# A change to a kernel

A Trainium2 kernel in raw Bass. Each change is traced through the code before it is run; then its result is given, and at the end why.

## The inputs

From the reference program:

~~~python
kernel_name = 'mk_vit_tower_cls_d4_tok_img256_r4_d806f5'
~~~

The reference program's inputs, by name, type and shape:

~~~text
x: float32 [8, 1, 1024, 64]
cls_tok: float32 [1, 1, 64]
L0_tok_d_gamma_batched: float32 [1024, 1024]
L0_tok_Wq: float32 [64, 64]
L0_tok_bq: float32 [64]
L0_tok_Wk: float32 [64, 64]
L0_tok_bk: float32 [64]
L0_tok_Wv: float32 [64, 64]
L0_tok_bv: float32 [64]
L0_tok_Wo: float32 [64, 64]
L0_tok_bo: float32 [64]
L0_tok_prelu_a: float32 []
L0_attn_Wq: float32 [64, 256]
L0_attn_Wkv: float32 [64, 512]
L0_attn_Wout: float32 [256, 64]
L0_attn_bout: float32 [64]
L0_attn_Wg: float32 [64, 256]
L0_attn_bg: float32 [256]
L0_attn_lq1: float32 [16]
L0_attn_lk1: float32 [16]
L0_attn_lq2: float32 [16]
L0_attn_lk2: float32 [16]
L0_attn_ln_gamma: float32 [32]
L0_attn_ln_beta: float32 [32]
L0_ffn_attention_mask: float32 [8, 1, 1, 1024]
L0_ffn_wr: float32 [64, 1]
L0_ffn_br: float32 [1]
L0_ffn_w1: float32 [64, 256]
L0_ffn_b1: float32 [256]
L0_ffn_w2: float32 [256, 64]
L0_ffn_b2: float32 [64]
L1_attn_Wq_comp: float32 [64, 64]
L1_attn_Wkv_comp: float32 [64, 64]
L1_attn_Wqc: float32 [64, 48]
L1_attn_Wqr: float32 [64, 16]
L1_attn_Wkc: float32 [64, 48]
L1_attn_Wkr: float32 [64, 16]
L1_attn_Wv: float32 [64, 64]
L1_ffn_weight: float32 [1, 8, 64, 64]
L1_ffn_proj_w: float32 [8, 64]
L1_ffn_proj_b: float32 [8]
L1_ffn_scale: float32 [1, 1, 64]
L2_attn_qkv_w: float32 [64, 192]
L2_attn_qkv_b: float32 [192]
L2_attn_proj_w: float32 [64, 64]
L2_attn_proj_b: float32 [64]
L2_attn_rpb_table: float32 [127, 8]
L2_ffn_Wg: float32 [64, 8]
L2_ffn_bg: float32 [8]
L2_ffn_W1: float32 [8, 64, 256]
L2_ffn_b1: float32 [8, 256]
L2_ffn_W2: float32 [8, 256, 64]
L2_ffn_b2: float32 [8, 64]
L3_attn_Wq: float32 [64, 64]
L3_attn_Wk: float32 [64, 64]
L3_attn_Wv: float32 [64, 64]
L3_ffn_ln1_w: float32 [64]
L3_ffn_ln2_w: float32 [64]
L3_ffn_wq: float32 [64, 64]
L3_ffn_wk: float32 [32, 64]
L3_ffn_wv: float32 [32, 64]
L3_ffn_wo: float32 [64, 64]
L3_ffn_router_w: float32 [8, 64]
L3_ffn_w1: float32 [8, 170, 64]
L3_ffn_w2: float32 [8, 64, 170]
L3_ffn_w3: float32 [8, 170, 64]
~~~

## The kernel

This version passes the check below. Parts that the changes do not touch are left out, as marked.

~~~python
import math
from contextlib import ExitStack, contextmanager
import concourse.bass as bass
from concourse import mybir
B, T0, D = 8, 1024, 64
T = T0 + 1
PT, NT = 114, 9
TP = PT * NT
NC, CW = 3, 342
TPB = 8
LAMBDA_INIT = 0.8 - 0.6 * math.exp(-0.3)
CAPACITY = T // 2 - 1
# ... lines 13 to 18 left out
def build(nc, A, scratch, out, stop_after=LAST):
    fp32, bf16 = mybir.dt.float32, mybir.dt.bfloat16
    ALU, ACT, AX = mybir.AluOpType, mybir.ActivationFunctionType, mybir.AxisListType
# ... lines 22 to 24 left out
    def sb(name, shape, dt=fp32):
        return stack.enter_context(nc.sbuf_tensor(name, shape, dt))
    @contextmanager
    def step(*names):
        used = pool_sems[0:len(names)]
        with nc.Block() as block:
            yield (block, *used)
        nc.all_engine_barrier(sems_to_clear=range(used[0].num, used[-1].num + 1))
    def chain(eng, sem):
        count = [0]
        def link(ins):
            count[0] += 1
            ins.then_inc(sem, 1)
            eng.wait_ge(sem, count[0])
        return link
    with stack:
        PS = stack.enter_context(nc.psum_tensor("PS", [128, 8, 512], fp32))
        ident = sb("ident", [128, 128])
        ident_bf = sb("ident_bf", [128, 128], bf16)
        flip = sb("flip", [PT, PT])
        mask_q = sb("mask_q", [PT, CW], bf16)
# ... lines 46 to 52 stand in the diff
        ones_row = sb("ones_row", [1, PT])
        real_row = sb("real_row", [PT, 1])
        split1 = sb("split1", [24, 1])
        split2 = sb("split2", [24, 1])
        gammaT = sb("gammaT", [128, 8, T0])
        bias_q = sb("bias_q", [PT, 2, 8, RPB])
# ... lines 59 to 65 stand in the diff
                           ("lk", 64), ("lks", 64), ("lv", 64), ("gWq", 64), ("gWk", 64), ("gWv", 64), ("fq", 64),
                           ("fqs", 64), ("fk", 32), ("fks", 32), ("fv", 32), ("fo", 64), ("router", 8)):
            W[name] = sb("w_" + name, [64, cols])
# ... lines 69 to 75 left out
        prelu = sb("prelu", [64, 1])
        bscale = sb("bscale", [64, 1])
# ... lines 78 to 84 stand in the diff
        stat = sb("stat", [PT, 4, 72])
        xT = sb("xT", [65, TP])
        FA = sb("FA", [128, 2, TP])
        FB = sb("FB", [128, 2, TP])
        parts = sb("parts", [128, 3, 2 * TP], bf16)
        pair_buffers = [(sb("q_pair0", [128, 2, TP], bf16), sb("k_pair0", [128, 2, TP], bf16)),
# ... lines 91 to 93 left out
        P = sb("P", [128, 4, TP])
# ... lines 95 to 100 left out
        partmax = sb("partmax", [PT, 2 * 4 * 3 * NC])
        mparts = sb("mparts", [12, 6, PT], bf16)
        wd = sb("wd", [PT, 8, NT])
        stat_rows = sb("stat_rows", [12, 2, PT])
# ... lines 105 to 110 stand in the diff
        tmp_pair = tuple(tmp[:, :, :].rearrange("p t n -> p (t n)").bitcast(bf16)[:, 2 * TP * s:2 * TP * s + 2 * TP].rearrange("p (u n) -> p u n", u=2) for s in (0, 1))
        wide_tiles = [rows[0:PT, CW * n:CW * n + CW] for rows, count in (
            (P[:, :, :].rearrange("p a n -> p (a n)"), 12), (gates[:, :, :].rearrange("p t n -> p (t n)"), 6),
            (tmp[:, :, :].rearrange("p t n -> p (t n)"), 6)) for n in range(count)]
        q114, k114 = att_rows[:, 0:TP], att_rows[:, TP:2 * TP]
        scr_qa, scr_ka, scr_qb, scr_kb, scr_qc, scr_kc, scr_t, scr_w = scratch
        def bcast(ap, n):
            return ap.unsqueeze(2).to_broadcast([ap.shape[0], ap.shape[1], n])
        loads = [(W["t" + n][0:64, half:half + 64], A["L0_tok_" + n]) for n in ("Wq", "Wk") for half in (0, 64)]
        loads += [(W["tW" + n][64:65, half:half + 64], A["L0_tok_b" + n]) for n in "qk" for half in (0, 64)]
        loads += [
                 (W["tWv"][0:64, :], A["L0_tok_Wv"]), (W["tWv"][64:65, :], A["L0_tok_bv"]),
                 (W["tWo"][0:64, :], A["L0_tok_Wo"]), (W["tWo"][64:65, :], A["L0_tok_bo"]),
# ... lines 124 to 130 stand in the diff
                 (W["cq"][:, :], A["L1_attn_Wq_comp"]), (W["ckv"][:, :], A["L1_attn_Wkv_comp"]),
                 (W["lq"][:, 0:48], A["L1_attn_Wqc"]), (W["lq"][:, 48:64], A["L1_attn_Wqr"]),
# ... lines 133 to 151 left out
        with step("weights_loaded", "zeroed", "made") as (block, weights_loaded, zeroed, made):
            @block.sync
            def _(sp):
                for dst, src in loads:
                    sp.dma_start(dst, src).then_inc(weights_loaded, 16)
                sp.wait_ge(weights_loaded, 16 * len(loads))
            @block.gpsimd
            def _(pool):
                cleared = [(t, 0.0) for t in (wsign, ident, ident_bf, flip, mask_q, mask_k, mask_diag, mask_cols, select_o)]
# ... lines 161 to 166 left out
                def where(ap, compare, fill, base, pattern, channel):
                    link(nc.gpsimd.affine_select(out=ap, in_=ap, compare_op=compare, fill=fill, base=base,
                                                 pattern=pattern, channel_multiplier=channel))
                for m in (ident, ident_bf):
                    where(m[:, :], ALU.not_equal, 1.0, 0, [[-1, 128]], 1)
                where(flip[:, :], ALU.not_equal, 1.0, 1 - PT, [[1, PT]], 1)
                where(mask_q[:, :], ALU.is_ge, NEG, 0, [[-1, CW]], 1)
                where(mask_k[:, :], ALU.is_ge, NEG, PT - CW, [[1, CW]], -1)
                where(mask_cols[:, :], ALU.is_gt, -1e10, 0, [[-1, TP]], 1)
# ... lines 176 to 182 stand in the diff
                link(nc.gpsimd.memset(select_o[0:64, 62:63], 1.0))
                link(nc.gpsimd.memset(select_o[64:128, 63:64], 1.0))
        with step("made", "raised", "loaded", "stored") as (block, made, raised, loaded, stored):
            table = FA[0:8, 0, 0:384]
# ... lines 187 to 189 left out
            def _(sp):
                sp.dma_start(raw[:, 0:RPB], A["rpbT"]).then_inc(loaded, 16)
                sp.dma_start(raw[:, RPB:2 * RPB], A["rpbT_flipped"]).then_inc(loaded, 16)
                sp.wait_ge(made, 11)
                sp.dma_start(scr_t[0], table).then_inc(stored, 16)
                sp.dma_start(scr_t[1], flipped).then_inc(stored, 16)
                sp.wait_ge(stored, 32)
            @block.vector
            def _(dve):
# ... lines 199 to 206 left out
                link(nc.vector.tensor_scalar(flipped[:, 227:227 + RPB], raw[:, RPB:2 * RPB], raw[:, RPB - 1:RPB], None, ALU.subtract))
                link(nc.vector.tensor_scalar_mul(ln_g[:, :], ln_g[:, :], 1.0 - LAMBDA_INIT))
# ... lines 209 to 215 stand in the diff
                    link(nc.vector.tensor_scalar_add(lam[:, n:n + 1], lam[:, 4:5], -LAMBDA_INIT))
                    link(nc.vector.memset(lam[:, n - 1:n], 1.0))
                heads = W["aWv"][:, :].rearrange("p (h n) -> p h n", n=32)
                link(nc.vector.reduce_sum(stat[0:64, 0, 0:8], heads, AX.X))
# ... lines 220 to 222 left out
            def _(act):
                act.wait_ge(made, 4)
                nc.scalar.activation(lam[:, 2:4], lam[:, 0:2], ACT.Exp).then_inc(raised, 1)
        with step("loaded", "split") as (block, loaded, split):
            whole = FB[0:24, :, :].rearrange("p a n -> p (a n)")
            @block.sync
            def _(sp):
                for half in range(2):
                    for part in range(3):
                        sp.dma_start(P[8 * part:8 * part + 8, half, 0:1024], A["L1_ffn_weightT"][:, 2048 * half:2048 * half + 1024]).then_inc(loaded, 16)
                        sp.dma_start(FA[8 * part:8 * part + 8, half, 0:1024], A["L1_ffn_weightT"][:, 2048 * half + 1024:2048 * half + 2048]).then_inc(loaded, 16)
# ... lines 234 to 241 left out
            def _(dve):
                dve.wait_ge(loaded, 16 * (12 + 32))
                link = chain(dve, split)
                for q, buf in enumerate((P[0:24, 0, 0:1024], FA[0:24, 0, 0:1024], P[0:24, 1, 0:1024], FA[0:24, 1, 0:1024])):
                    dst = wsign[0:24, 1024 * q:1024 * q + 1024]
                    work = FB[0:24, 0, 0:1024]
# ... lines 248 to 256 left out
            def _(sp):
                for t in range(8):
                    if t >= 2:
                        sp.wait_ge(transposed, t - 1)
                    sp.dma_start(P[:, t % 2, 0:T0], A["L0_tok_d_gamma_batched"][128 * t:128 * t + 128, :]).then_inc(loaded[t % 2], 16)
# ... lines 262 to 273 left out
            def _(act):
                act.wait_ge(b1_turned, 1)
                nc.scalar.activation(b1_cols[:, :], PS[:, 7, 0:18], ACT.Copy).then_inc(b1_turned, 1)
                for t in range(8):
                    act.wait_ge(transposed, t + 1)
                    nc.scalar.activation(gammaT[:, :, 128 * t:128 * t + 128].rearrange("p (a s) n -> p a s n", a=2),
                                         PS[:, 2 * (t % 2):2 * (t % 2) + 2, :].rearrange("p a (s n) -> p a s n", n=128),
                                         ACT.Copy).then_inc(copied, 1)
# ... lines 282 to 290 left out
        def token_banks(width, terms, consume):
            per = min(512 // width, NT)
# ... lines 293 to 303 left out
            def _(pe):
                for n, (fill, _) in enumerate(units):
                    if n >= 8:
                        pe.wait_ge(consumed, n - 7)
                    fill(PS[:, n % 8, :]).then_inc(product, 1)
# ... lines 309 to 317 left out
                    def _(pool):
                        for ap in clear:
                            nc.gpsimd.memset(ap, 0.0).then_inc(cleared, 1)
# ... lines 321 to 324 left out
        def tile(ap, t):
            return ap[:, PT * t:PT * t + PT]
        def chunk(ap, c):
            return ap[:, CW * c:CW * c + CW]
# ... lines 329 to 345 left out
                def _(pool):
                    pool.wait_ge(variance, 1)
                    nc.gpsimd.tensor_tensor(stat[:, 0, 0:NT], stat[:, 3, 0:NT], minus_half[:, :], ALU.pow).then_inc(rstd, 1)
        def to_features(src, rows, dst, pad=True, scale=None):
            with step("transposed", "copied") as (block, transposed, copied):
                @block.tensor
                def _(pe):
                    for g, s in enumerate(src):
                        for t in range(NT):
                            last = nc.tensor.transpose(PS[0:rows, 3 * g + t // 3, PT * (t % 3):PT * (t % 3) + PT], s[:, t, :],
                                                       ident[0:PT, 0:PT])
                            if t % 3 == 2:
                                last.then_inc(transposed, 1)
# ... lines 359 to 375 left out
        def store_stacked(x, rows, groups, scr, splits, scale=1.0, beside=()):
# ... lines 377 to 401 left out
        def stacked_attention(nh, d, scr_q, scr_k, shared_keys, width, shared_values, causal, bias, keys_each, pair_buffers, ring_tiles, combine):
            K = 6 * d
            G = 4
# ... lines 405 to 468 left out
            with step("scores_a", "taken", "scores_b", "raised", "summed", "max_ready", "turn_full", "turn_free",
# ... lines 470 to 521 left out
                def _(pe):
# ... lines 523 to 545 left out
                    def key_major(n):
# ... lines 547 to 555 left out
                        biased = bias and j >= 7 and c == 0
# ... lines 557 to 607 left out
                def _(act):
# ... lines 609 to 613 left out
                    copied = 0
# ... lines 615 to 626 left out
                def _(dve):
# ... lines 628 to 641 left out
                    if padded:
                        for g in range(slots):
                            for q, _ in of_group(g):
                                nc.vector.memset(q[0:PT, :, :], 0.0).then_inc(cleared, 1)
                    turn = 0
                    for n, (s, u, t, kc) in enumerate(units_a):
                        dve.wait_ge(scores_a, n + 1)
                        nc.vector.tensor_reduce(part[:, s % 2, row_of(u), t % 3, kc:kc + 1], PS[0:PT, 3 + n % 3, 0:CW], AX.X, ALU.max).then_inc(taken, 1)
# ... lines 650 to 661 left out
                def _(dve):
                    nc.vector.tensor_scalar_mul(ap, ap, real_row[:, :]).then_inc(masked, 1)
        def set_ones(ap):
            with step("set") as (block, done):
# ... lines 666 to 682 stand in the diff
            def share(n):
                first = n % SHARES
# ... lines 685 to 711 stand in the diff
                        sp.dma_start(share(n), scr_w[e:e + 1, CW * c:CW * c + CW].to_broadcast([128, CW])).then_inc(share_in[n % SHARES], 16)
                @block.tensor
                def _(pe):
                    def accumulator(c, j):
                        return PS[64 * j:64 * j + D, 6 + c % 2, 0:CW]
                    def first(n):
                        c, e = units[n]
                        for j in range(per):
# ... lines 720 to 733 stand in the diff
                        pe.wait_ge(weighted, 2 * n + 2)
                        if e == 0 and c >= 2:
                            pe.wait_ge(added, c - 1)
# ... lines 737 to 744 stand in the diff
                        pe.wait_ge(gathered, c + 1)
                        for t in range(3):
# ... lines 747 to 754 stand in the diff
                        if n < NU:
                            first(n)
                        if n >= LAG:
                            second(n - LAG)
                        for c in range(NC - 1):
                            if n == min((c + 1) * count + LAG + 1, (c + 2) * count + LAG - 1):
                                fold_out(c)
# ... lines 762 to 773 stand in the diff
                            if b1 is not None:
                                nc.scalar.activation(hid(n, j), PS[0:F, bank, 0:CW], func, bias=b1[:, 2 * e + j:2 * e + j + 1]).then_inc(activated, 1)
                            else:
# ... lines 777 to 783 stand in the diff
                                pool.wait_ge(hidden_ready, 2 * (n - 3) + 2)
                            nc.gpsimd.tensor_tensor(high[:, CW * (n % 3):CW * (n % 3) + CW], chunk(xT[0:64], c), share(n)[0:64], ALU.mult).then_inc(doubled, 1)
                @block.vector
                def _(dve):
                    def gather(c):
                        dve.wait_ge(output, (c + 1) * count)
                        nc.vector.tensor_copy(chunk(folded, c), PS[:, 6 + c % 2, 0:CW]).then_inc(gathered, 1)
                    def add_out(c):
                        dve.wait_ge(folded_out, c + 1)
                        tiles = PS[0:PT, 6 + c % 2, 0:3 * D].rearrange("p (t n) -> p t n", n=D)
                        nc.vector.tensor_tensor(h[:, 3 * c:3 * c + 3, :], h[:, 3 * c:3 * c + 3, :], tiles, ALU.add).then_inc(added, 1)
# ... lines 795 to 805 stand in the diff
                                gather(done)
                            if n == min((done + 1) * count + 4, NU - 1):
# ... lines 808 to 810 left out
        def route_top2(weights, K, probabilities):
# ... lines 812 to 814 left out
            with step("linked", "shift_ready", "raised") as (block, linked, shift_ready, raised):
                @block.vector
                def _(dve):
                    link = chain(dve, linked)
                    link(nc.vector.reduce_max(stat[:, 0, 0:NT], logit, AX.X))
                    nc.vector.tensor_tensor(shifted, logit, bcast(stat[:, 0, 0:NT], 8), ALU.subtract).then_inc(shift_ready, 1)
# ... lines 821 to 828 left out
                    for e in range(8):
                        own = score[:, :, e:e + 1]
# ... lines 831 to 842 left out
                def _(act):
                    act.wait_ge(shift_ready, 1)
                    nc.scalar.activation(raised_, shifted, ACT.Exp).then_inc(raised, 1)
        def tokenise():
# ... lines 847 to 856 left out
            X, Q, K, V, WO, H = range(6)
# ... lines 858 to 882 left out
            with step("made", "x_even", "x_odd", "cls_in", "scores", "decayed", "summed", "ret_out", "filled", "act_took", "dve_took", "linked",
                      "stored_even", "stored_odd") as (
                    block, made, x_even, x_odd, cls_in, scores, decayed, summed, ret_out, filled, act_took, dve_took, linked, stored_even, stored_odd):
                loaded, stored = (x_even, x_odd), (stored_even, stored_odd)
# ... lines 887 to 910 left out
                def _(pool):
                    for e in range(2):
                        nc.gpsimd.memset(hTs[e][:, T:TP], 0.0).then_inc(made, 1)
                        nc.gpsimd.memset(rets[e][64:65, :], 1.0).then_inc(made, 1)
                    nc.gpsimd.memset(xs[1][64:65, :], 1.0).then_inc(made, 1)
# ... lines 916 to 930 left out
                            last = nc.tensor.matmul(bank, W[("tWq", "tWk")[kind == K]][:, :], xs[e][:, cols], start=True, stop=True)
                        elif kind == V:
                            for t in range(8):
                                last = nc.tensor.matmul(bank[:, D * t:D * t + D], xs[e][:, 128 * t:128 * t + 128], W["tWv"][:, :], start=True, stop=True)
                        elif kind == WO:
                            pe.wait_ge(ret_out, 2 * b + half + 1)
                            last = nc.tensor.matmul(bank[0:64, :], W["tWo"][:, :], rets[e][:, cols], start=True, stop=True)
# ... lines 938 to 1015 left out
                def _(dve):
                    link = chain(dve, linked)
                    def take(n):
                        kind, b, half = small[n]
                        if kind in ON_ACT:
                            return
                        bank, e = PS[:, 5 + n % 3, :], b % 2
# ... lines 1023 to 1045 left out
        def normed(eps=1e-5):
            normalise(h[:, :, :], xn[:, :, :], True, eps)
            to_features([xn], 64, [xT[0:64, :]])
        def differential_attention():
# ... lines 1050 to 1059 left out
            to_gates = token_banks(256, lambda t: [(tile(xT, t), W["aWg"][:, :])],
                                   lambda t0, t1, tiles: nc.scalar.activation(gates[:, t0:t1, :], tiles, ACT.Sigmoid))
# ... lines 1062 to 1075 left out
            with step("linked", "variance", "deviation", "product", "consumed") as (block, linked, variance, deviation, product, consumed):
# ... lines 1077 to 1079 left out
                def _(pe):
                    for n, (fill, _) in enumerate(to_gates):
                        fill(PS[:, n, :]).then_inc(product, 1)
                @block.vector
                def _(dve):
# ... lines 1085 to 1088 left out
                    nc.vector.tensor_scalar(stat[:, 3, :], stat[:, 2, :], 1.0 / 32, 1e-5, ALU.mult, ALU.add).then_inc(variance, 1)
# ... lines 1090 to 1097 left out
                def _(act):
                    for n, (_, take) in enumerate(to_gates):
                        act.wait_ge(product, n + 1)
                        take(PS[:, n, :]).then_inc(consumed, 1)
                    act.wait_ge(variance, 1)
# ... lines 1103 to 1140 stand in the diff
                                               rope[0:rows, table + g, CW * c:CW * c + CW], ALU.mult)
            feature_products(2, lambda g, c: [((main, swapped)[g], chunk(x, c))], consume)
            with step("linked") as (block, linked):
                @block.vector
                def _(dve):
                    link = chain(dve, linked)
                    link(nc.vector.tensor_tensor(dst, dst, FB[0:rows, 1, :], ALU.add))
                    if scale != 1.0:
                        link(nc.vector.tensor_scalar_mul(dst, dst, scale))
# ... lines 1150 to 1164 left out
                def _(pe):
                    for t in range(NT):
                        last = nc.tensor.transpose(PS[0:1, t // 3, PT * (t % 3):PT * (t % 3) + PT], negmax[:, 0, t:t + 1], ident[0:PT, 0:PT])
                    last.then_inc(transposed, 1)
                @block.vector
                def _(dve):
                    dve.wait_ge(transposed, 1)
                    nc.vector.tensor_copy(q65[64:65, :].rearrange("p (c n) -> p c n", n=CW), PS[0:1, 0:3, 0:CW]).then_inc(copied, 1)
# ... lines 1173 to 1186 left out
                def _(dve):
                    for t in range(NT):
                        b0, nb = 3 * (t % 2), t // 3 + 1
                        dve.wait_ge(scores, t + 1)
                        nc.vector.tensor_reduce(negmax[:, 0, t:t + 1], PS[0:PT, b0:b0 + nb, 0:CW], AX.XY, ALU.max, negate=True).then_inc(taken, 1)
        def wide_values_pass():
            with step("scores", "raised", "summed", "linked") as (block, scores, raised, summed, linked):
# ... lines 1194 to 1196 left out
                def _(pe):
# ... lines 1198 to 1203 left out
                    for j in range(NT):
# ... lines 1205 to 1207 left out
                        for c in range(c0, NC):
                            first = r if c == c0 else 0
# ... lines 1210 to 1239 left out
        def binary_experts():
# ... lines 1241 to 1253 left out
            with step("cleared", "gate_sums", "gated", "x_signed", "mixed", "signed", "multiplied", "summed", "scaled", "turned", "added") as (
                    block, cleared, gate_sums, gated, x_signed, mixed, signed, multiplied, summed, scaled, turned, added):
                @block.gpsimd
                def _(pool):
                    nc.gpsimd.memset(gate, 0.0).then_inc(cleared, 1)
                @block.tensor
                def _(pe):
# ... lines 1261 to 1269 left out
                    def turn(c):
                        pe.wait_ge(scaled, c + 1)
                        if c:
                            pe.wait_ge(added, c)
                        for t in range(3):
                            last = nc.tensor.matmul(PS[0:PT, 7, D * t:D * t + D], tile(q65[0:64], 3 * c + t), ident[0:64, 0:64], start=True, stop=True)
                        last.then_inc(turned, 1)
# ... lines 1277 to 1303 left out
                def _(dve):
# ... lines 1305 to 1316 left out
                    for n, (c, o) in enumerate(units):
# ... lines 1318 to 1320 left out
                        nc.vector.tensor_tensor(in_ring(prb, n), in_ring(sgb, n), chunk(signs, c).unsqueeze(1).to_broadcast([128, 2, CW]), ALU.mult).then_inc(multiplied, 1)
# ... lines 1322 to 1327 left out
        def relative_attention():
# ... lines 1329 to 1337 left out
            def combine(dve, link, g, c, O, free):
# ... lines 1339 to 1341 left out
                nc.vector.tensor_tensor(heads, O[:, :, :, 0:8], over(rec, 8), ALU.mult).then_inc(free[0], 1)
            stacked_attention(8, 8, scr_qb, scr_kb, False, 9, False, False, True, 1, [*pair_buffers[0:3], tmp_pair], wide_tiles[0:18], combine)
            to_features([sq], 64, [xT[0:64, :]], pad=False)
            token_products(64, lambda t: [(tile(xT, t), W["wproj"][:, :])], add_to_h)
# ... lines 1346 to 1352 stand in the diff
            q, k = FA[0:64, 0, :], FA[0:64, 1, :]
            feature_products(2, lambda g, c: [(W[("gWq", "gWk")[g]][:, :], chunk(x64, c))], copy_chunk([q, k], 64), on="scalar", clear=[FA[64:128, :, :]])
            q, k = FA[:, 0, :], FA[:, 1, :]
# ... lines 1356 to 1358 left out
            with step("scores", "maxed", "raised", "divided", "summed", "linked") as (block, scores, maxed, raised, divided, summed, linked):
# ... lines 1360 to 1405 left out
                def _(act):
                    for j in range(NT):
# ... lines 1408 to 1411 left out
                        nc.scalar.activation(P[0:PT, j % 2, 0:CW * nb].rearrange("p (c n) -> p c n", n=CW), PS[0:PT, b0:b0 + nb, 0:CW], ACT.Exp,
                                             bias=negmax[:, 1, j:j + 1], scale=0.125, accum_out=stat[:, 0, j:j + 1]).then_inc(raised, 1)
        def grouped_block():
# ... lines 1415 to 1426 left out
            def combine(dve, link, g, c, O, free):
# ... lines 1428 to 1430 left out
                nc.vector.tensor_tensor(heads, O[:, :, :, 0:16], over(rec, 16), ALU.mult).then_inc(free[0], 1)
# ... lines 1432 to 1435 left out
            with step("added") as (block, added):
                @block.vector
                def _(dve):
                    nc.vector.tensor_tensor(h[:, :, :], h[:, :, :], xn[:, :, :], ALU.add).then_inc(added, 1)
# ... lines 1440 to 1449 stand in the diff
                @block.gpsimd
                def _(pool):
                    nc.gpsimd.memset(h[:, full, :], 0.0).then_inc(cleared, 1)
                @block.sync
                def _(sp):
                    sp.dma_start(h[:, 0:full, :], out[:, 0:full * PT, :].rearrange("b (t p) d -> b p t d", p=PT)[b]).then_inc(loaded, 16)
                    sp.wait_ge(cleared, 1)
                    sp.dma_start(h[0:T - full * PT, full, :], out[:, full * PT:T, :][b]).then_inc(loaded, 16)
                    sp.wait_ge(loaded, 32)
            for layer in layers[0:stop_after - 1]:
                layer()
            with step("stored") as (block, stored):
                @block.sync
                def _(sp):
                    full = NT - 1
                    sp.dma_start(out[:, 0:full * PT, :].rearrange("b (t p) d -> b p t d", p=PT)[b], h[:, 0:full, :]).then_inc(stored, 16)
                    sp.dma_start(out[:, full * PT:T, :][b], h[0:T - full * PT, full, :]).then_inc(stored, 16)
                    sp.wait_ge(stored, 32)
def diagonal(scr, which, head, first, width):
    base = scr[which, head]
    return bass.AP(base.tensor, base.offset + first - (PT - 1), [[1, PT], [1, width]])
def _layout(inputs):
# ... lines 1472 to 1498 left out
    half = lambda n: np.arange(n) ^ 8
# ... lines 1500 to 1517 left out
def kernel(**inputs):
# ... lines 1519 to 1523 left out
    arrays, A = {}, {}
    for name, a in _layout(inputs).items():
        arrays["in_" + name] = a
        A[name] = nc.dram_tensor("in_" + name, a.shape, _mybir.dt.from_np(a.dtype), kind="ExternalInput").ap()
# ... lines 1528 to 1537 left out
~~~

## The check

Each version is built for the chip and then run in the instruction-level simulator with its race detector on. The run must end, and the outputs must be finite and agree with the reference within bounds. A version can fail by a data race, a semaphore race, a deadlock, NaN or inf, wrong values, a read of memory that it has not written, or a refusal by the build. The simulator fills memory that was never written with NaN and refuses most reads of bytes that still belong to an earlier tile.

## Change 1, to the kernel above

~~~diff
--- before.py
+++ after.py
@@ -46,7 +46,7 @@
         mask_k = sb("mask_k", [PT, CW], bf16)
         mask_cols = sb("mask_cols", [PT, TP])
         mask_diag = sb("mask_diag", [PT, CW])
-        earlier = sb("earlier", [PT, 2 * TP], bf16)
+        earlier = sb("earlier", [PT, PT], bf16)
         select_o = sb("select_o", [128, 128], bf16)
         fold = sb("fold", [128, D])
         minus_half = sb("minus_half", [PT, NT])
@@ -59,7 +59,7 @@
         bias_k = sb("bias_k", [PT, 2, 8, 128])
         wsign = sb("wsign", [128, 64 * 64], bf16)
         W = {}
-        for name, cols in (("tWq", 128), ("tWk", 128), ("tWv", 64), ("tWo", 64), ("aWg", 256), ("wr", 1), ("rWg", 8),
+        for name, cols in (("tWq", 128), ("tWk", 128), ("tWv", 64), ("tWo", 64), ("aWg", 256), ("rWg", 8),
                            ("qkv", 192), ("wproj", 64)):
             W[name] = sb("w_" + name, [65, cols])
         for name, cols in (("aWq", 256), ("aWk", 256), ("aWv", 256), ("cq", 64), ("ckv", 64), ("lq", 64), ("lqs", 64),
@@ -78,7 +78,8 @@
         rms1 = sb("rms1", [64, 1])
         rms2 = sb("rms2", [64, 1])
         rope = sb("rope", [64, 4, TP])
-        wr_b = sb("wr_b", [65, PT])
+        wr_b = sb("wr_b", [64, PT])
+        wr_col = sb("wr_col", [64, 1])
         h = sb("h", [PT, NT, D])
         xn = sb("xn", [PT, NT, D])
         sq = sb("sq", [PT, NT, D])
@@ -105,6 +106,16 @@
         b1_cols = sb("b1_cols", [128, 18])
         b2 = sb("b2", [8, D])
         b1_rows = tmp[0:18, 0, 0:128]
+        late = gammaT[:, :, :].rearrange("p a n -> p (a n)")
+        def of_late(first, count):
+            return late[:, first:first + count]
+        erf_in = of_late(0, 1024).rearrange("p (e n) -> p e n", n=128)
+        erf_out = of_late(1024, 1024).rearrange("p (e g n) -> p e g n", g=2, n=D)
+        gated_in = of_late(2048, 1360).rearrange("p (e n) -> p e n", n=170)
+        gated_out = of_late(3408, 1024).rearrange("p (e g n) -> p e g n", g=2, n=D)
+        mod_in, mod_out = of_late(4432, 128), of_late(4560, 128).rearrange("p (g n) -> p g n", n=D)
+        x2 = of_late(4688, TP)
+        mod_b2, mod_br = of_late(8018, 1), of_late(8019, 1)
         routing_rows = tmp[0:8 * NT, 0, 0:PT]
         lg = sb("lg", [PT, 5, NT, 8])
         cmp8 = tmp[:, :, 0:64].rearrange("p t (a b) -> p t a b", b=8)
@@ -124,7 +135,7 @@
                  (W["aWq"][:, :], A["L0_attn_Wq"]), (W["aWk"][:, :], A["L0_attn_Wkv"][:, 0:256]),
                  (W["aWv"][:, :], A["L0_attn_Wkv"][:, 256:512]),
                  (W["aWg"][0:64, :], A["L0_attn_Wg"]), (W["aWg"][64:65, :], A["L0_attn_bg"]),
-                 (W["wr"][0:64, :], A["L0_ffn_wr"]), (W["wr"][64:65, :], A["L0_ffn_br"]),
+                 (wr_col[:, :], A["L0_ffn_wr"]),
                  (W["rWg"][0:64, :], A["L2_ffn_Wg"]), (W["rWg"][64:65, :], A["L2_ffn_bg"]),
                  (W["qkv"][0:64, :], A["L2_attn_qkv_w"]), (W["qkv"][64:65, :], A["L2_attn_qkv_b"]),
                  (W["wproj"][0:64, :], A["L2_attn_proj_w"]), (W["wproj"][64:65, :], A["L2_attn_proj_b"]),
@@ -176,7 +187,7 @@
                 where(mask_cols[:, T:TP], ALU.is_gt, NEG, -1, [[-1, 1]], 0)
                 where(mask_diag[:, :], ALU.is_gt, -1e10, 0, [[-1, CW]], 1)
                 where(mask_diag[:, :], ALU.is_gt, NEG, PT, [[-1, CW]], 0)
-                where(earlier[:, :], ALU.is_gt, 0.0, TP, [[-1, 2 * TP]], 1)
+                where(earlier[:, :], ALU.is_gt, 0.0, 0, [[-1, PT]], 1)
                 where(real_row[:, :], ALU.is_gt, 0.0, PT - 1, [[0, 1]], -1)
                 where(split1[:, :], ALU.is_ge, 0.0, -8, [[0, 1]], 1)
                 where(split2[:, :], ALU.is_ge, 0.0, -16, [[0, 1]], 1)
@@ -209,7 +220,7 @@
                 link(nc.vector.tensor_scalar_mul(ln_b[:, :], ln_b[:, :], 1.0 - LAMBDA_INIT))
                 link(nc.vector.memset(wr_b[:, :], 1.0))
                 link(nc.vector.tensor_tensor(fold[:, :], ident[:, 0:D], ident[:, D:2 * D], ALU.add))
-                link(nc.vector.tensor_scalar_mul(wr_b[:, :], wr_b[:, :], W["wr"][:, :]))
+                link(nc.vector.tensor_scalar_mul(wr_b[:, :], wr_b[:, :], wr_col[:, :]))
                 dve.wait_ge(raised, 1)
                 link(nc.vector.tensor_tensor(lam[:, 4:5], lam[:, 3:4], lam[:, 2:3], ALU.subtract))
                 for n in (9, 11):
@@ -666,17 +677,32 @@
                 @block.gpsimd
                 def _(pool):
                     nc.gpsimd.memset(ap, 1.0).then_inc(done, 1)
-        def experts(count, hidden, func, w1, b1, w3, w2, b2_all):
+        def load_experts():
+            by_half = A["L2_ffn_W1"].rearrange("e p (g n) -> g p e n", g=2)
+            loads = [(erf_in[64 * g:64 * g + 64, :, :], by_half[g]) for g in range(2)]
+            loads += [(erf_out[:, :, g, :], A["L2_ffn_W2"].rearrange("e (g p) n -> g p e n", g=2)[g]) for g in range(2)]
+            loads += [(b2[:, :], A["L2_ffn_b2"])]
+            loads += [(gated_in[0:64, :, :], A["L3_ffn_w1T"].rearrange("e p n -> p e n")), (gated_in[64:128, :, :], A["L3_ffn_w3T"].rearrange("e p n -> p e n"))]
+            loads += [(gated_out[0:85, :, g, :], A["L3_ffn_w2T"].rearrange("e (g p) n -> g p e n", g=2)[g]) for g in range(2)]
+            loads += [(mod_in[64 * g:64 * g + 64, :], A["L0_ffn_w1"].rearrange("p (g n) -> g p n", g=2)[g]) for g in range(2)]
+            loads += [(mod_out[:, g, :], A["L0_ffn_w2"].rearrange("(g p) n -> g p n", g=2)[g]) for g in range(2)]
+            loads += [(mod_b2[0:D, :], A["L0_ffn_b2"].rearrange("o n -> n o")), (mod_br[0:PT, :], A["L0_ffn_br"].to_broadcast([PT, 1]))]
+            with step("weights_in", "cleared") as (block, weights_in, cleared):
+                @block.gpsimd
+                def _(pool):
+                    nc.gpsimd.memset(mod_b2[:, :], 0.0).then_inc(cleared, 1)
+                @block.sync
+                def _(sp):
+                    sp.wait_ge(cleared, 1)
+                    for dst, src in loads:
+                        sp.dma_start(dst, src).then_inc(weights_in, 16)
+                    sp.wait_ge(weights_in, 16 * len(loads))
+        def experts(count, hidden, func, w_in, b1, gated, w_out, biased):
             F = hidden // 2
-            per = 2 if w3 is not None else 1
+            per = 2 if gated else 1
             SLOTS, SHARES, LAG = 3, 6, 2
             units = [(c, e) for c in range(NC) for e in range(count)]
             NU = len(units)
-            w_in = parts[:, :, :].rearrange("p a n -> p (a n)").bitcast(fp32)
-            w_out = pair_buffers[0][1][:, :, :].rearrange("p u n -> p (u n)").bitcast(fp32)
-            n_in = count * (hidden if w3 is not None else F)
-            w_in = w_in[:, 0:n_in].rearrange("p (e n) -> p e n", e=count)
-            w_out = w_out[:, 0:count * 2 * D].rearrange("p (e g n) -> p e g n", g=2, n=D)
             wd_rows, wdT = routing_rows, FB[0:count, 0, :]
             high, folded = FB[64:128, 0, :], FB[:, 1, :]
             shares = scr_w[0:count, :]
@@ -685,27 +711,17 @@
                 return P[:, first // 3, CW * (first % 3):CW * (first % 3) + CW]
             def hid(n, j):
                 return FA[0:F, j, CW * (n % 3):CW * (n % 3) + CW]
-            with step("transposed", "copied", "stored", "weights_in", "rows_in", "doubled", "hidden_ready", "activated", "weighted",
+            with step("transposed", "copied", "stored", "rows_in", "doubled", "hidden_ready", "activated", "weighted",
                       "output", "gathered", "folded_out", "added", "share_0", "share_1", "share_2", "share_3", "share_4", "share_5") as (
-                    block, transposed, copied, stored, weights_in, rows_in, doubled, hidden_ready, activated, weighted,
+                    block, transposed, copied, stored, rows_in, doubled, hidden_ready, activated, weighted,
                     output, gathered, folded_out, added, *share_in):
-                n_weights = 3
                 @block.sync
                 def _(sp):
-                    if w3 is None:
-                        for half in range(2):
-                            sp.dma_start(w_in[64 * half:64 * half + 64, :, :], w1.rearrange("e p (g n) -> g p e n", g=2)[half]).then_inc(weights_in, 16)
-                    else:
-                        sp.dma_start(w_in[0:64, :, :], w1.rearrange("e p n -> p e n")).then_inc(weights_in, 16)
-                        sp.dma_start(w_in[64:128, :, :], w3.rearrange("e p n -> p e n")).then_inc(weights_in, 16)
-                    for g in range(2):
-                        sp.dma_start(w_out[0:F, :, g, :], w2.rearrange("e (g p) n -> g p e n", g=2)[g]).then_inc(weights_in, 16)
                     sp.wait_ge(copied, 1)
                     sp.dma_start(shares.rearrange("e (t n) -> (e t) n", n=PT), wd_rows[0:count * NT, :]).then_inc(stored, 16)
                     sp.wait_ge(stored, 16)
-                    if b2_all is not None:
+                    if biased:
                         sp.dma_start(wdT, shares).then_inc(rows_in, 16)
-                        sp.dma_start(b2[0:count, :], b2_all).then_inc(rows_in, 16)
                     for n, (c, e) in enumerate(units):
                         if n >= SHARES:
                             sp.wait_ge(weighted, 2 * (n - SHARES) + 2)
@@ -720,14 +736,14 @@
                             m = per * n + j
                             bank = 2 * (m % SLOTS)
                             if m >= SLOTS:
-                                if w3 is not None:
+                                if gated:
                                     pe.wait_ge(weighted, m - SLOTS + 1)
                                 else:
                                     pe.wait_ge(activated, 2 * (m - SLOTS) + 2)
-                            if w3 is not None:
+                            if gated:
                                 pe.wait_ge(doubled, n + 1)
                             nc.tensor.matmul(PS[0:F, bank, 0:CW], w_in[0:64, e, F * j:F * j + F], chunk(xT[0:64], c), start=True, stop=True)
-                            x_high = high[:, CW * (n % 3):CW * (n % 3) + CW] if w3 is not None else chunk(high, c)
+                            x_high = high[:, CW * (n % 3):CW * (n % 3) + CW] if gated else chunk(high, c)
                             nc.tensor.matmul(PS[0:F, bank + 1, 0:CW], w_in[64:128, e, F * j:F * j + F], x_high, start=True, stop=True).then_inc(hidden_ready, 1)
                     def second(n):
                         c, e = units[n]
@@ -737,8 +753,8 @@
                         for j in range(2):
                             last = nc.tensor.matmul(accumulator(c, j), w_out[0:F, e, j, :], hid(n, j), start=(e == 0), stop=(e == count - 1),
                                                     skip_group_check=True)
-                        if e == 0 and b2_all is not None:
-                            pe.wait_ge(rows_in, 32)
+                        if e == 0 and biased:
+                            pe.wait_ge(rows_in, 16)
                             last = nc.tensor.matmul(accumulator(c, 0), b2[0:count, :], chunk(wdT, c), start=False, stop=(count == 1), skip_group_check=True)
                         last.then_inc(output, 1)
                     def fold_out(c):
@@ -747,8 +763,7 @@
                             last = nc.tensor.matmul(PS[0:PT, 6 + c % 2, D * t:D * t + D], tile(folded, 3 * c + t), fold[:, :], start=True, stop=True)
                         last.then_inc(folded_out, 1)
                     nc.tensor.transpose(PS[0:count * NT, 7, 0:PT], wd[:, 0:count, :].rearrange("p e t -> p (e t)"), ident[0:PT, 0:PT]).then_inc(transposed, 1)
-                    pe.wait_ge(weights_in, 64)
-                    if w3 is None:
+                    if not gated:
                         pe.wait_ge(doubled, 1)
                     pe.wait_ge(copied, 1)
                     for n in range(NU + LAG):
@@ -762,12 +777,12 @@
                     fold_out(NC - 1)
                 @block.scalar
                 def _(act):
-                    if w3 is None:
+                    if not gated:
                         nc.scalar.activation(high, xT[0:64, :], ACT.Copy).then_inc(doubled, 1)
                     for n, (c, e) in enumerate(units):
                         for j in range(2):
-                            m = per * n + (j if w3 is not None else 0)
-                            bank = 2 * (m % SLOTS) + (0 if w3 is not None else j)
+                            m = per * n + (j if gated else 0)
+                            bank = 2 * (m % SLOTS) + (0 if gated else j)
                             act.wait_ge(hidden_ready, m + 1)
                             if n >= 3:
                                 act.wait_ge(output, n - 2)
@@ -777,7 +792,7 @@
                                 nc.scalar.activation(hid(n, j), PS[0:F, bank, 0:CW], func).then_inc(activated, 1)
                 @block.gpsimd
                 def _(pool):
-                    if w3 is not None:
+                    if gated:
                         for n, (c, e) in enumerate(units):
                             pool.wait_ge(share_in[n % SHARES], 16 * (n // SHARES + 1))
                             if n >= 3:
@@ -795,11 +810,11 @@
                     dve.wait_ge(transposed, 1)
                     nc.vector.tensor_copy(wd_rows[0:count * NT, :], PS[0:count * NT, 7, 0:PT]).then_inc(copied, 1)
                     for n, (c, e) in enumerate(units):
-                        if w3 is None:
+                        if not gated:
                             dve.wait_ge(share_in[n % SHARES], 16 * (n // SHARES + 1))
                         for j in range(2):
                             dve.wait_ge(activated, 2 * n + j + 1)
-                            other = share(n)[0:F] if w3 is None else PS[0:F, 2 * ((per * n + j) % SLOTS) + 1, 0:CW]
+                            other = share(n)[0:F] if not gated else PS[0:F, 2 * ((per * n + j) % SLOTS) + 1, 0:CW]
                             nc.vector.tensor_tensor(hid(n, j), hid(n, j), other, ALU.mult).then_inc(weighted, 1)
                         for done in range(NC - 1):
                             if n == min((done + 1) * count + 2, NU - 1):
@@ -1103,38 +1118,134 @@
                     nc.scalar.activation(stat[:, 2, :], stat[:, 3, :], ACT.Sqrt).then_inc(deviation, 1)
             to_features([att[:, :, 0:128], att[:, :, 128:256]], 128, [FA[:, 0, :], FA[:, 1, :]], pad=False)
             token_products(64, lambda t: [(tile(FA[:, 0], t), aWout[:, 0, :]), (tile(FA[:, 1], t), aWout[:, 1, :]), (ones_row[:, :], aBout[:, :])], add_to_h)
+        def normalise_chunks(dve, link, src, dst, variance, rstd, normed, layer, eps):
+            base = src
+            if layer:
+                link(nc.vector.reduce_sum(stat[:, 0, 0:NT], src, AX.X))
+                link(nc.vector.tensor_scalar_mul(stat[:, 1, 0:NT], stat[:, 0, 0:NT], -1.0 / D))
+                link(nc.vector.tensor_tensor(dst, src, bcast(stat[:, 1, 0:NT], D), ALU.add))
+                base = dst
+            link(nc.vector.tensor_tensor(sq[:, :, :], base, base, ALU.mult))
+            link(nc.vector.reduce_sum(stat[:, 2, 0:NT], sq[:, :, :], AX.X))
+            nc.vector.tensor_scalar(stat[:, 3, 0:NT], stat[:, 2, 0:NT], 1.0 / D, eps, ALU.mult, ALU.add).then_inc(variance, 1)
+            dve.wait_ge(rstd, 1)
+            for c in range(NC):
+                t0, t1 = 3 * c, 3 * c + 3
+                nc.vector.tensor_tensor(dst[:, t0:t1, :], base[:, t0:t1, :], bcast(stat[:, 0, t0:t1], D), ALU.mult).then_inc(normed, 1)
+        def raise_variance(pool, variance, rstd):
+            pool.wait_ge(variance, 1)
+            nc.gpsimd.tensor_tensor(stat[:, 0, 0:NT], stat[:, 3, 0:NT], minus_half[:, :], ALU.pow).then_inc(rstd, 1)
+        def turn(pe, src, normed, turned):
+            for c in range(NC):
+                pe.wait_ge(normed, c + 1)
+                for t in range(3):
+                    last = nc.tensor.transpose(PS[0:64, c, PT * t:PT * t + PT], src[:, 3 * c + t, :], ident[0:PT, 0:PT])
+                last.then_inc(turned, 1)
+        def take_low(dve, turned, x_low):
+            for c in range(NC):
+                dve.wait_ge(turned, c + 1)
+                n = CW - (c == NC - 1)
+                nc.vector.tensor_copy(x2[0:64, CW * c:CW * c + n], PS[0:64, c, 0:n]).then_inc(x_low, 1)
+            nc.vector.tensor_copy(x2[0:64, T:TP], PS[0:64, 0, 0:1]).then_inc(x_low, 1)
+        def take_high(act, turned, x_high):
+            for c in range(NC):
+                act.wait_ge(turned, c + 1)
+                n = CW - (c == NC - 1)
+                nc.scalar.activation(x2[64:128, CW * c:CW * c + n], PS[0:64, c, 0:n], ACT.Copy).then_inc(x_high, 1)
+            nc.scalar.activation(x2[64:128, T:TP], PS[0:64, 0, 0:1], ACT.Copy).then_inc(x_high, 1)
+        def x_landed(pe, c, *copies):
+            for copied in copies:
+                pe.wait_ge(copied, c + 1 if c < NC - 1 else NC + 1)
         def mixture_of_depths():
-            normed()
-            with step("product", "copied", "linked") as (block, product, copied, linked):
-                wb = P[0:PT, 0, :]
+            b1 = b1_cols[:, 16:18]
+            wb, work, folded = P[0:PT, 0, :], P[0:PT, 1, :], FB[:, 1, :]
+            def hid(c, j):
+                return FA[:, j, CW * c:CW * c + CW]
+            with step("linked", "variance", "rstd", "normed", "turned", "x_low", "x_high", "depth", "depth_out", "residual", "hidden_ready",
+                      "activated", "output", "gathered", "folded_out", "added") as (
+                    block, linked, variance, rstd, normed, turned, x_low, x_high, depth, depth_out, residual, hidden_ready,
+                    activated, output, gathered, folded_out, added):
+                def turn_back_bank(c):
+                    return PS[0:PT, 6 + c % 2, 0:3 * D]
+                def turn_back(pe, c):
+                    pe.wait_ge(gathered, c + 1)
+                    if c >= 2:
+                        pe.wait_ge(added, 3 * (c - 1))
+                    for t in range(3):
+                        last = nc.tensor.matmul(PS[0:PT, 6 + c % 2, D * t:D * t + D], tile(folded, 3 * c + t), fold[:, :], start=True, stop=True)
+                    last.then_inc(folded_out, 1)
                 @block.tensor
                 def _(pe):
+                    turn(pe, xn, normed, turned)
                     for c in range(NC):
-                        last = nc.tensor.matmul(PS[0:PT, c, 0:CW], wr_b[:, :], chunk(xT, c), start=True, stop=True)
-                    last.then_inc(product, 1)
+                        x_landed(pe, c, x_low)
+                        nc.tensor.matmul(PS[0:PT, 3 + c, 0:CW], wr_b[:, :], chunk(x2[0:64], c), start=True, stop=True).then_inc(depth, 1)
+                    for c in range(NC):
+                        bank = (6, 0, 2)[c]
+                        x_landed(pe, c if c == 0 else NC - 1, x_high)
+                        for half in range(2):
+                            rows = slice(64 * half, 64 * half + 64)
+                            last = nc.tensor.matmul(PS[:, bank + half, 0:CW], mod_in[rows, :], chunk(x2[rows], c), start=True, stop=True)
+                            if c == 2 and half == 0:
+                                pe.wait_ge(depth_out, 1)
+                        last.then_inc(hidden_ready, 1)
+                    for c in range(NC):
+                        pe.wait_ge(activated, 2 * c + 2)
+                        pe.wait_ge(depth_out, 3)
+                        if c >= 2:
+                            pe.wait_ge(gathered, c - 1)
+                        for j in range(2):
+                            last = nc.tensor.matmul(PS[64 * j:64 * j + 64, 4 + c % 2, 0:CW], mod_out[:, j, :], hid(c, j), start=True, stop=True)
+                        last.then_inc(output, 1)
+                        if c:
+                            turn_back(pe, c - 1)
+                    turn_back(pe, NC - 1)
                 @block.scalar
                 def _(act):
-                    act.wait_ge(product, 1)
-                    nc.scalar.activation(wb.rearrange("p (c n) -> p c n", n=CW), PS[0:PT, 0:3, 0:CW], ACT.Copy).then_inc(copied, 1)
+                    take_high(act, turned, x_high)
+                    for c in range(NC):
+                        act.wait_ge(depth, c + 1)
+                        nc.scalar.activation(chunk(wb, c), PS[0:PT, 3 + c, 0:CW], ACT.Identity, bias=mod_br[0:PT, :]).then_inc(depth_out, 1)
+                    for c in range(NC):
+                        act.wait_ge(hidden_ready, c + 1)
+                        for j in range(2):
+                            nc.scalar.activation(hid(c, j), PS[:, (6, 0, 2)[c] + j, 0:CW], ACT.Gelu_apprx_tanh, bias=b1[:, j:j + 1]).then_inc(activated, 1)
+                    for c in range(NC):
+                        act.wait_ge(output, c + 1)
+                        nc.scalar.activation(chunk(folded, c), PS[:, 4 + c % 2, 0:CW], ACT.Identity, bias=mod_b2[:, :]).then_inc(gathered, 1)
+                @block.gpsimd
+                def _(pool):
+                    raise_variance(pool, variance, rstd)
+                    pool.wait_ge(normed, NC)
+                    nc.gpsimd.tensor_tensor(h[:, :, :], h[:, :, :], xn[:, :, :], ALU.add).then_inc(residual, 1)
                 @block.vector
                 def _(dve):
                     link = chain(dve, linked)
-                    own, more, ties = stat[:, 0, 0:NT], stat[:, 1, 0:NT], stat[:, 2, 0:NT]
-                    work = P[0:PT, 1, :]
-                    dve.wait_ge(copied, 1)
+                    normalise_chunks(dve, link, h[:, :, :], xn[:, :, :], variance, rstd, normed, True, 1e-5)
+                    take_low(dve, turned, x_low)
+                    own, counts = stat[:, 0, 0:NT], stat[:, 1:4, 0:NT]
+                    more, after, ties = stat[:, 1, 0:NT], stat[:, 2, 0:NT], stat[:, 3, 0:NT]
+                    dve.wait_ge(depth_out, 3)
+                    link(nc.vector.memset(more[:, 0:1], 0.0))
                     link(nc.vector.tensor_tensor(work.rearrange("p (t n) -> p t n", n=PT), wb.rearrange("p (t n) -> p t n", n=PT),
                                                  ident[0:PT, 0:PT].unsqueeze(1).to_broadcast([PT, NT, PT]), ALU.mult))
                     link(nc.vector.reduce_sum(own, work.rearrange("p (t n) -> p t n", n=PT), AX.X))
                     for t in range(NT):
-                        link(nc.vector.tensor_scalar(work[:, 0:T], wb[:, 0:T], own[:, t:t + 1], None, ALU.is_gt, ALU.add, accum_out=more[:, t:t + 1]))
-                        link(nc.vector.scalar_tensor_tensor(work[:, 0:T], wb[:, 0:T], own[:, t:t + 1], earlier[:, TP - PT * t:TP - PT * t + T],
+                        before, last = PT * t, min(PT * t + PT, T)
+                        if t:
+                            link(nc.vector.tensor_scalar(work[:, 0:before], wb[:, 0:before], own[:, t:t + 1], None, ALU.is_ge, ALU.add, accum_out=more[:, t:t + 1]))
+                        link(nc.vector.tensor_scalar(work[:, before:T], wb[:, before:T], own[:, t:t + 1], None, ALU.is_gt, ALU.add, accum_out=after[:, t:t + 1]))
+                        link(nc.vector.scalar_tensor_tensor(work[:, before:last], wb[:, before:last], own[:, t:t + 1], earlier[:, 0:last - before],
                                                             ALU.is_equal, ALU.mult, accum_out=ties[:, t:t + 1]))
+                    link(nc.vector.tensor_tensor(more, more, after, ALU.add))
                     link(nc.vector.tensor_tensor(more, more, ties, ALU.add))
                     link(nc.vector.tensor_scalar(more, more, float(CAPACITY), None, ALU.is_lt))
                     link(nc.vector.tensor_tensor(wd[:, 0, :], more, own, ALU.mult))
-                    link(nc.vector.tensor_tensor(h[:, :, :], h[:, :, :], xn[:, :, :], ALU.add))
-            experts(1, 256, ACT.Gelu_apprx_tanh, A["L0_ffn_w1"].rearrange("(e p) n -> e p n", e=1), b1_cols[:, 16:18], None,
-                    A["L0_ffn_w2"].rearrange("(e p) n -> e p n", e=1), A["L0_ffn_b2"])
+                    dve.wait_ge(residual, 1)
+                    for t in range(NT):
+                        dve.wait_ge(folded_out, t // 3 + 1)
+                        nc.vector.scalar_tensor_tensor(h[:, t, :], turn_back_bank(t // 3)[:, D * (t % 3):D * (t % 3) + D], wd[:, 0, t:t + 1], h[:, t, :],
+                                                       ALU.mult, ALU.add).then_inc(added, 1)
         def rotate(dst, main, swapped, rows, table, x, scale=1.0):
             def consume(g, c, bank):
                 return nc.vector.tensor_tensor(chunk((dst, FB[0:rows, 1])[g], c), bank[0:rows, :],
@@ -1346,7 +1457,7 @@
         def erf_experts():
             normed()
             route_top2(W["rWg"][:, :], 65, False)
-            experts(8, 256, ACT.Gelu, A["L2_ffn_W1"], b1_cols[:, 0:16], None, A["L2_ffn_W2"], A["L2_ffn_b2"])
+            experts(8, 256, ACT.Gelu, erf_in, b1_cols[:, 0:16], False, erf_out, True)
         def column_attention():
             normed()
             x64 = xT[0:64]
@@ -1440,10 +1551,11 @@
             normalise(xn[:, :, :], tmp[:, :, 0:64], False, 1e-6)
             to_features([tmp[:, :, 0:64]], 64, [xT[0:64, :]], scale=rms2[:, :])
             route_top2(W["router"][:, :], 64, True)
-            experts(8, 170, ACT.Silu, A["L3_ffn_w1T"], None, A["L3_ffn_w3T"], A["L3_ffn_w2T"], None)
+            experts(8, 170, ACT.Silu, gated_in, None, True, gated_out, False)
         layers = [differential_attention, mixture_of_depths, latent_attention, binary_experts, relative_attention, erf_experts,
                   column_attention, grouped_block]
         tokenise()
+        load_experts()
         with nc.Fori(0, B) as b:
             with step("cleared", "loaded") as (block, cleared, loaded):
                 full = NT - 1
~~~

### Trace

1. Hunks, in order.
 - `earlier` shrinks to [114,114] bf16, with `affine_select` base 0.
 - `W["wr"]` goes. `wr_col` [64,1] is loaded instead, and `wr_b` becomes [64,114].
 - `late` is a flat fp32 view of `gammaT` (8192 columns) that holds expert weights, `x2`, `mod_b2` and `mod_br`.
 - `load_experts` is one step after `tokenise()`, with semaphores `weights_in` and `cleared`.
 - `experts` loses its weight DMAs and `weights_in`, and its `rows_in` target drops from 32 to 16.
 - `mixture_of_depths` becomes one step with 16 semaphores, PSUM banks 0 to 7 and buffers `x2`, `P`, `FA`, `FB[:,1]`, `stat`, `wd`, `h`, `xn`.
 - The callers change, and `load_experts()` runs before the batch loop.

2. `earlier`. The old slice started at `TP - PT*t`, so it kept p + PT*t > j. The new table keeps p > j, and j is now counted from the tile start. At t=0 it spans 0:114. At t=8, `before`=912 and `last`=1025, so both operands have 113 columns. The counts become `is_ge` before the tile, `is_gt` from the tile on, and equal-and-earlier inside it. That is the same rank. `more[:,0:1]` is not written by the loop at t=0, but `memset(more[:, 0:1], 0.0)` writes it. The initial fill of `earlier` is left out.

3. `wr_b`. The memset is linked, then it is multiplied by `wr_col[:, :]` on 64 matching partitions, loaded in the first step. The bias that was row 64 is now `bias=mod_br[0:PT, :]`. All rows of `wb` receive the same sum, so `own` taken through the identity still matches its column exactly.

4. `late` layout: 0–1024, –2048, –3408, –4432, –4560, –4688, `x2` to 5714, then 8018 and 8019. Nothing overlaps, and all is under 8192. Could `gammaT` still be in use? The printed lines fill it before `tokenise()`, and each step ends in an all-engine barrier. Any use in left-out layer lines cannot be seen.

5. `load_experts` shapes: `erf_in[64g..]` is [64,8,128], `gated_out[0:85]` matches 170/2, `mod_in` takes w1's halves and `mod_out` takes w2's. `mod_b2` is zeroed on 128 rows and the DMA overwrites rows 0 to 63. Is that ordered? `sp.wait_ge(cleared, 1)` stands before the DMAs. The final wait is 16 times the list length, before the barrier.

6. `experts`. The removed wait `pe.wait_ge(weights_in, 64)` guarded weights that now land in an earlier step. `rows_in` has one DMA (16), which agrees with `wait_ge(rows_in, 16)`. `b2` for eight experts is loaded once, and the mixture no longer overwrites it. Bank use is unchanged.

7. Normalisation in the mixture. DVE increments `variance`. Pool reads `stat[:,3]`, writes `stat[:,0]` and increments `rstd`, and DVE waits for it. `normed` goes 1, 2, 3. DVE reuses `stat[:,0]` for `own` only after `turned`>=3, which follows `normed`>=3, so the unlinked reads are finished. Pool adds `xn` to `h` after `normed`=3, and DVE touches `h` again after `residual`.

8. Column T: chunk 2 copies 341 columns, up to 1025, and the fourth copy fills 1025 from bank 0 column 0. `x_landed` for c=2 asks for 4, so `x2` is complete before it is read.

9. Bank reuse by PE.
 - Depth writes banks 3, 4 and 5.
 - Hidden c=0 uses 6 and 7. Hidden c=1 uses 0 and 1 after `x_high`=4, with `x_low`=4 already waited for.
 - Hidden c=2 uses bank 2, then 3 after `depth_out`>=1.
 - Output uses 4, 5, 4 after `depth_out`>=3, the third after `gathered`>=1.
 - Turn-back uses 6, 7, 6. Bank 6 was drained before `activated`>=2, and its second use waits `added`>=3, the three tile adds of chunk 0.

 Each PE write follows the readers of its bank.

10. Progress. ACT runs copies, depth copies, activations, gathers. PE needs `x_high`, then `depth_out`, `activated`, `gathered`, each for the first time in that order. DVE's `depth_out`>=3 needs only depth matmuls, which need only `x_low`. The last `turn_back` needs `added`=3, and DVE reaches that from `folded_out`=1. No cycle. Each semaphore has one incrementing engine and rising targets.

11. Arithmetic. The halves land on PSUM rows 0–63 and 64–127, and `fold` sums them. b2 is added on the low rows only, then multiplied by `wd`. That equals the old gate times (output + b2). The final `scalar_tensor_tensor` has one PSUM input, which is legal.

12. What about two readers of one bank? `take_low` on DVE does `dve.wait_ge(turned, c + 1)` and reads `PS[0:64, c, 0:n]`. `take_high` on ACT does `act.wait_ge(turned, c + 1)` and reads the same `PS[0:64, c, 0:n]`. For c=0, `turned`=1 releases both, and each reads 342 columns of bank 0, quadrants 0 and 1. For c=1 and c=2 the same happens in banks 1 and 2. The final one-column copies both return to bank 0. Neither engine waits on `x_low` or `x_high`; only PE does. Nothing puts one read before the other.

13. Is a read against a read harmless? For data dependence, yes, since neither changes the bytes. The Trainium skill's PSUM page, however, measures every pairing of two different engines on one bank and quadrant as a `PSUM_COLLISION`, ScalarE read with VectorE read included, with wrong data returned. Its rule is to guard by bank and quadrant. The new access breaks it in the first batch trip. The printed `experts` lines place ACT and DVE on bank pairs `2*(m%SLOTS)` and `+1`, so they offer no sanctioned case of shared reading.

14. Weighing. Shapes, semaphore counts, PE bank reuse and weight lifetimes close. The one fault is the unordered DVE and ACT reading of banks 0 to 2 in `mixture_of_depths`: both engines are released by one increment and occupy the bank for hundreds of columns. The doubt is whether the detector counts two reads as a bank conflict; if it does not, nothing else printed stops a pass. The forecast is a PSUM bank conflict, reported as a race.

Verdict before the run: it fails with a data race (chance of passing: 45 in 100).

### Result

The version failed with a data race.

~~~text
PsumBankConflict: PSUM bank conflict (core 0): Activation READ(PS) and the earlier DVE READ(PS) both use PSUM bank 0, partitions 0-31, and nothing orders them: the earlier instruction is DVE instruction #705 and engine Activation is only synchronized with DVE instructions through #702.
Prior Instruction I-7388 : DVE TensorCopy wait:S[step_4]>=1 out=[dt.float32@gammaT_set+4688:[[8192, 64], [1, 342]]] in=[dt.float32@PS_set:[[4096, 64], [1, 342]]]  update:S[step_5]++1
Current Instruction I-7337 : ACT Activation wait:S[step_4]>=1 out=[dt.float32@gammaT_set+528976:[[8192, 64], [1, 342]]] in=[dt.float32@PS_set:[[4096, 64], [1, 342]], 0, 1, 0] func=ActivationFunctionType.Copy  update:S[step_6]++1
~~~

## Trying a fix

Step 12 found this fault. The message's `step_4` is `turned`, `step_5` is `x_low` and `step_6` is `x_high`; DVE #705 is `take_low`'s first copy, and #702, the first `normed` product, is the last that Activation knows of. The tail copies share bank 0 too.

~~~diff
--- before.py
+++ after.py
@@ -1203,4 +1203,5 @@
                 @block.scalar
                 def _(act):
+                    act.wait_ge(x_low, NC + 1)
                     take_high(act, turned, x_high)
                     for c in range(NC):
~~~

All four `x_low` increments, the tail copy's included, now precede ACT's first read, so banks 0 to 2 never have two unordered readers. No deadlock arises: `take_low` needs only `turned`, which needs only `normed`, and neither waits for ACT. PE already waits for both copies before it reuses those banks. What remains is a fault hidden behind this one, in the ranking, the later banks or the left-out uses of `gammaT`; the printed orderings make a pass likely. Chance of passing: 86 in 100.

The patched version passed the check.

The pass, which is in the simulator and not on a chip, confirms that ordering ACT's copies after all four `x_low` increments removes the conflict. The patch cures the fault: no bank keeps two unordered readers. It gives up the overlap of ACT's copies with DVE's. Because `take_low` reads bank 0 again at its end, a wait for `c + 1` before each of ACT's chunks would not be enough by itself: ACT's first copy would still be unordered with that tail copy. No other printed place needs the same mend.

## Why change 1 failed

The rule that decides the case is in the Trainium skill's PSUM page: two different engines may not use one bank and quadrant at the same time, reads included. A wait that both share on the producer orders each after PE, but not one after the other.

Before the change, the second copy was `nc.scalar.activation(high, xT[0:64, :], ACT.Copy)` in `experts`. It read SBUF, in a step after the one that wrote `xT`.

That page measured ScalarE read with VectorE read raising the error, with readers mostly getting wrong data, so on a chip these reads, if they overlap, could raise the error and return wrong data.

The trace in hindsight. The forecast named the right fault, with a chance of passing of 45 in 100. Steps 12 and 13 decided it: the first found the two readers, the second the rule against them.

The result settles the doubt in step 14: the detector does count two reads as a bank conflict. Its other half, that nothing else printed stops a pass, is borne out by the patched version. The later pairs of step 12, in banks 1 and 2 and the one-column copies, follow from the same code, but the message names only bank 0; the one added wait orders all of them.

Step 10 is inexact where it says that `depth_out`>=3 "needs only depth matmuls": ACT makes those increments after `take_high`, so they also need `turned`. Its conclusion, that there is no cycle, holds.

Step 4, on other uses of `gammaT`, and step 2, on the first fill of `earlier`, rested on left-out lines. The patched version leaves both as they are and passes.

To carry over. When a change makes two different engines use one PSUM bank and quadrant, whether at the same bytes or not, check that one access is ordered after the other, even if both only read; a shared wait on the producer does not order them.
